# Tidying of semaphore declarations and long lines in the token, mixer, norm and FFN phases of a fused state-space and FFN tower, with one mixer semaphore renamed

A Trainium2 kernel in raw Bass, reviewed for correctness before it was run.

## The reference

~~~python
import numpy as np
import jax
import jax.numpy as jnp
def _softmax(x, axis=-1):
    return jax.nn.softmax(x, axis=axis)
def _gelu(x):
    return jax.nn.gelu(x, approximate=True)
def _silu(x):
    return jax.nn.silu(x)
def _sigmoid(x):
    return jax.nn.sigmoid(x)
def _layernorm(x, axis=-1, eps=1e-05):
    m = jnp.mean(x, axis=axis, keepdims=True)
    v = jnp.var(x, axis=axis, keepdims=True)
    return (x - m) / jnp.sqrt(v + eps)
def _scatter_add(tgt, idx, src, axis=0):
    return tgt.at[idx].add(src)
def _segment_sum(src, seg, n):
    return jax.ops.segment_sum(src, seg, n)
kernel_name = 'mk_vit_tower_postln_d1_tok_img2048_r4_60be21'
def setup_inputs(seed: int=0):
    np.random.seed(seed)
    _w = jnp.asarray
    def _rec_inputs():
        import jax
        import jax.numpy as jnp
        _rk = jax.random.key(seed)
        x = -0.00340659 + 1.00146 * jax.random.normal(jax.random.fold_in(_rk, 1), (8, 256, 64, 2), jnp.float32)
        return x
    x = _rec_inputs()
    def _L0_tok_setup():
        import jax, jax.numpy as jnp
        import numpy as np
        CH, H, N, N_SSM, SEQ_L = (1, 256, 64, 256, 512)
        def _kernel(C_ri, log_dt, B_ri, inv_A_real, A_imag, L):
            C = C_ri[..., 0] + 1j * C_ri[..., 1]
            B = B_ri[..., 0] + 1j * B_ri[..., 1]
            A = -jnp.exp(inv_A_real) + 1j * A_imag
            rep = log_dt.shape[0] // inv_A_real.shape[0]
            B = jnp.tile(B, (rep, 1))
            A = jnp.tile(A, (rep, 1))
            dt = jnp.exp(log_dt)
            dtA = A * dt[:, None]
            Ct = B[None] * C / (1.0 - dtA / 2) * dt[:, None]
            dA = (1.0 + dtA / 2) / (1.0 - dtA / 2)
            dA_log = jnp.log(dA)
            l = jnp.arange(L, dtype=jnp.float32)
            V = jnp.exp(dA_log[:, :, None] * l)
            K = 2.0 * jnp.einsum('chn,hnl->chl', Ct, V).real
            return K
        key = jax.random.key(seed)
        ks = jax.random.split(key, 5)
        return {'C_ri': jax.random.normal(ks[0], (CH, H, N, 2), dtype=jnp.float32), 'log_dt': jax.random.normal(ks[1], (H,), dtype=jnp.float32), 'B_ri': jax.random.normal(ks[2], (N_SSM, N, 2), dtype=jnp.float32), 'inv_A_real': jax.random.normal(ks[3], (N_SSM, N), dtype=jnp.float32), 'A_imag': jax.random.normal(ks[4], (N_SSM, N), dtype=jnp.float32), 'L': SEQ_L}
    _L0_tok_all = _L0_tok_setup()
    _L0_tok_in = {k: v for k, v in _L0_tok_all.items() if k in ('log_dt', 'B_ri', 'inv_A_real', 'A_imag')}
    del _L0_tok_all
    def _L0_attn_setup():
        import jax, jax.numpy as jnp
        import numpy as np
        B_, S_, E_ = (1, 512, 512)
        NH, P_, N_, G_, K_, CS = (64, 64, 128, 1, 4, 64)
        INTER = NH * P_
        CONV_DIM = INTER + 2 * G_ * N_
        PROJ = INTER + CONV_DIM + NH
        EPS = 1e-05
        def segsum(x):
            L = x.shape[-1]
            i = jnp.arange(L)
            strict = i[:, None] > i[None, :]
            X = jnp.where(strict, x[..., :, None], 0.0)
            S = jnp.cumsum(X, axis=-2)
            return jnp.where(i[:, None] >= i[None, :], S, -jnp.inf)
        key = jax.random.key(seed)
        ks = jax.random.split(key, 6)
        return {'input_states': jax.random.normal(ks[0], (B_, S_, E_), dtype=jnp.float32), 'mask': jnp.ones((B_, 1, S_), dtype=jnp.int32), 'W_in': jax.random.normal(ks[1], (PROJ, E_), dtype=jnp.float32) * 0.02, 'conv_w': jax.random.normal(ks[2], (CONV_DIM, K_), dtype=jnp.float32) * 0.2, 'conv_b': jnp.zeros((CONV_DIM,), dtype=jnp.float32), 'dt_bias': jnp.ones((NH,), dtype=jnp.float32), 'A_log': jnp.log(jnp.arange(1, NH + 1, dtype=jnp.float32)), 'D': jnp.ones((NH,), dtype=jnp.float32), 'norm_w': jnp.ones((INTER,), dtype=jnp.float32), 'W_out': jax.random.normal(ks[3], (E_, INTER), dtype=jnp.float32) * 0.02}
    _L0_attn_all = _L0_attn_setup()
    _L0_attn_in = {k: v for k, v in _L0_attn_all.items() if k in ('mask', 'W_in', 'conv_w', 'conv_b', 'dt_bias', 'A_log', 'D', 'norm_w', 'W_out')}
    del _L0_attn_all
    def _L0_ffn_setup():
        import jax, jax.numpy as jnp
        import numpy as np
        DIM_IN = 512
        DIM_HIDDEN = 2048
        key = jax.random.key(seed)
        k_x, k_g, k_u, k_d = jax.random.split(key, 4)
        s_in = 1.0 / np.sqrt(DIM_IN)
        s_hid = 1.0 / np.sqrt(DIM_HIDDEN)
        x = jax.random.normal(k_x, (4, 512, DIM_IN), dtype=jnp.float32)
        w_gate = jax.random.uniform(k_g, (DIM_HIDDEN, DIM_IN), jnp.float32, -s_in, s_in)
        w_up = jax.random.uniform(k_u, (DIM_HIDDEN, DIM_IN), jnp.float32, -s_in, s_in)
        w_down = jax.random.uniform(k_d, (DIM_IN, DIM_HIDDEN), jnp.float32, -s_hid, s_hid)
        return {'x': x, 'w_gate': w_gate, 'w_up': w_up, 'w_down': w_down}
    _L0_ffn_all = _L0_ffn_setup()
    _L0_ffn_in = {k: v for k, v in _L0_ffn_all.items() if k in ('w_gate', 'w_up', 'w_down')}
    del _L0_ffn_all
    return {'x': x, 'L0_tok_log_dt': _L0_tok_in['log_dt'], 'L0_tok_B_ri': _L0_tok_in['B_ri'], 'L0_tok_inv_A_real': _L0_tok_in['inv_A_real'], 'L0_tok_A_imag': _L0_tok_in['A_imag'], 'L0_attn_mask': _L0_attn_in['mask'], 'L0_attn_W_in': _L0_attn_in['W_in'], 'L0_attn_conv_w': _L0_attn_in['conv_w'], 'L0_attn_conv_b': _L0_attn_in['conv_b'], 'L0_attn_dt_bias': _L0_attn_in['dt_bias'], 'L0_attn_A_log': _L0_attn_in['A_log'], 'L0_attn_D': _L0_attn_in['D'], 'L0_attn_norm_w': _L0_attn_in['norm_w'], 'L0_attn_W_out': _L0_attn_in['W_out'], 'L0_ffn_w_gate': _L0_ffn_in['w_gate'], 'L0_ffn_w_up': _L0_ffn_in['w_up'], 'L0_ffn_w_down': _L0_ffn_in['w_down']}
def reference(x, L0_tok_log_dt, L0_tok_B_ri, L0_tok_inv_A_real, L0_tok_A_imag, L0_attn_mask, L0_attn_W_in, L0_attn_conv_w, L0_attn_conv_b, L0_attn_dt_bias, L0_attn_A_log, L0_attn_D, L0_attn_norm_w, L0_attn_W_out, L0_ffn_w_gate, L0_ffn_w_up, L0_ffn_w_down):
    import jax
    import jax.numpy as jnp
    def _L0_tok_ref(C_ri, log_dt, B_ri, inv_A_real, A_imag, L):
        import jax, jax.numpy as jnp
        import numpy as np
        CH, H, N, N_SSM, SEQ_L = (1, 256, 64, 256, 512)
        def _kernel(C_ri, log_dt, B_ri, inv_A_real, A_imag, L):
            C = C_ri[..., 0] + 1j * C_ri[..., 1]
            B = B_ri[..., 0] + 1j * B_ri[..., 1]
            A = -jnp.exp(inv_A_real) + 1j * A_imag
            rep = log_dt.shape[0] // inv_A_real.shape[0]
            B = jnp.tile(B, (rep, 1))
            A = jnp.tile(A, (rep, 1))
            dt = jnp.exp(log_dt)
            dtA = A * dt[:, None]
            Ct = B[None] * C / (1.0 - dtA / 2) * dt[:, None]
            dA = (1.0 + dtA / 2) / (1.0 - dtA / 2)
            dA_log = jnp.log(dA)
            l = jnp.arange(L, dtype=jnp.float32)
            V = jnp.exp(dA_log[:, :, None] * l)
            K = 2.0 * jnp.einsum('chn,hnl->chl', Ct, V).real
            return K
        return _kernel(C_ri, log_dt, B_ri, inv_A_real, A_imag, L)
    def _L0_attn_ref(input_states, mask, W_in, conv_w, conv_b, dt_bias, A_log, D, norm_w, W_out):
        import jax, jax.numpy as jnp
        import numpy as np
        B_, S_, E_ = (1, 512, 512)
        NH, P_, N_, G_, K_, CS = (64, 64, 128, 1, 4, 64)
        INTER = NH * P_
        CONV_DIM = INTER + 2 * G_ * N_
        PROJ = INTER + CONV_DIM + NH
        EPS = 1e-05
        def segsum(x):
            L = x.shape[-1]
            i = jnp.arange(L)
            strict = i[:, None] > i[None, :]
            X = jnp.where(strict, x[..., :, None], 0.0)
            S = jnp.cumsum(X, axis=-2)
            return jnp.where(i[:, None] >= i[None, :], S, -jnp.inf)
        B, S, E = input_states.shape
        proj = input_states @ W_in.T
        gate = proj[..., :INTER]
        h_BC = proj[..., INTER:INTER + CONV_DIM]
        dt = proj[..., INTER + CONV_DIM:]
        xpad = jnp.pad(h_BC, ((0, 0), (K_ - 1, 0), (0, 0)))
        conv = conv_b
        for i in range(K_):
            conv = conv + xpad[:, i:i + S, :] * conv_w[:, i]
        h_BC = jax.nn.silu(conv)
        hidden = h_BC[..., :INTER]
        Bm = h_BC[..., INTER:INTER + G_ * N_]
        Cm = h_BC[..., INTER + G_ * N_:]
        A = -jnp.exp(A_log)
        dt = jnp.clip(jax.nn.softplus(dt + dt_bias), 0.0)
        Hs = hidden.reshape(B, S, NH, P_).astype(jnp.float32)
        Bm = jnp.tile(Bm.reshape(B, S, G_, N_).astype(jnp.float32), (1, 1, NH // G_, 1))
        Cm = jnp.tile(Cm.reshape(B, S, G_, N_).astype(jnp.float32), (1, 1, NH // G_, 1))
        D_resid = D[None, None, :, None] * Hs
        Hdt = Hs * dt[..., None]
        At = A * dt
        C_ = S // CS
        Hc = Hdt.reshape(B, C_, CS, NH, P_)
        Ac = At.reshape(B, C_, CS, NH)
        Bc = Bm.reshape(B, C_, CS, NH, N_)
        Cc = Cm.reshape(B, C_, CS, NH, N_)
        Ap = jnp.transpose(Ac, (0, 3, 1, 2))
        A_cum = jnp.cumsum(Ap, axis=-1)
        L_tri = jnp.exp(segsum(Ap))
        Gm = jnp.einsum('bclhn,bcshn->bclsh', Cc, Bc)
        M = Gm * jnp.transpose(L_tri, (0, 2, 3, 4, 1))
        Yd = jnp.einsum('bclsh,bcshp->bclhp', M, Hc)
        decay = jnp.exp(A_cum[..., -1:] - A_cum)
        Bd = Bc * jnp.transpose(decay, (0, 2, 3, 1))[..., None]
        states = jnp.einsum('bclhn,bclhp->bchpn', Bd, Hc)
        Sd = jnp.transpose(jnp.exp(A_cum), (0, 2, 3, 1))
        Yoff = jnp.einsum('bclhn,bchpn->bclhp', Cc, states) * Sd[..., None]
        y = (Yd + Yoff).reshape(B, S, NH, P_) + D_resid
        y = y.reshape(B, S, INTER)
        yf = y.astype(jnp.float32) * jax.nn.silu(gate.astype(jnp.float32))
        var = jnp.mean(yf * yf, axis=-1, keepdims=True)
        yn = norm_w * (yf * jax.lax.rsqrt(var + EPS))
        return yn @ W_out.T
    def _L0_ffn_ref(x, w_gate, w_up, w_down):
        import jax, jax.numpy as jnp
        import numpy as np
        DIM_IN = 512
        DIM_HIDDEN = 2048
        gate = jnp.einsum('bsd,hd->bsh', x, w_gate)
        up = jnp.einsum('bsd,hd->bsh', x, w_up)
        gated = jax.nn.silu(gate) * up
        return jnp.einsum('bsh,dh->bsd', gated, w_down)
    h = _L0_tok_ref(x, L0_tok_log_dt, L0_tok_B_ri, L0_tok_inv_A_real, L0_tok_A_imag, 512)
    h = _layernorm(h + _L0_attn_ref(h, L0_attn_mask, L0_attn_W_in, L0_attn_conv_w, L0_attn_conv_b, L0_attn_dt_bias, L0_attn_A_log, L0_attn_D, L0_attn_norm_w, L0_attn_W_out), axis=-1)
    h = _layernorm(h + _L0_ffn_ref(h, L0_ffn_w_gate, L0_ffn_w_up, L0_ffn_w_down), axis=-1)
    return h
_drawn_inputs = setup_inputs
def setup_inputs(seed=0):
    import zlib
    import numpy as np
    out = dict(_drawn_inputs(seed))
    spreads = {'L0_attn_conv_b': (0.0, 0.1),
     'L0_attn_dt_bias': (1.0, 0.6),
     'L0_attn_D': (1.0, 0.2),
     'L0_attn_norm_w': (1.0, 0.2)}
    factors = {'L0_attn_A_log': 5.031}
    for name, (base, spread) in spreads.items():
        noise = np.random.default_rng([zlib.crc32(name.encode()), seed]).standard_normal(out[name].shape)
        drawn = base * np.exp(spread * noise) if base else spread * noise
        out[name] = jnp.asarray(drawn.astype(out[name].dtype))
    for name, factor in factors.items():
        out[name] = (out[name] * factor).astype(out[name].dtype)
    return out
~~~

## The kernel before

This version passed the check below.

Parts that the change does not touch are left out, as marked.

~~~python
from contextlib import ExitStack
import concourse.bass as bass
from concourse import mybir
F32 = mybir.dt.float32
F32R = mybir.dt.float32r
ALU = mybir.AluOpType
ACT = mybir.ActivationFunctionType
P = 128
NB, H, NS = 8, 256, 64
E = 512
TOK = NB * H
KE = E // P
INTER, HEADS, HD = 4096, 64, 64
NJ = INTER // P
TAPS = 4
CHUNK = 64
TBW = 512
NT = TOK // TBW
CP = TBW // P
TT = TOK // P
NM = 2048 // P
NPAR = 8
EPS = 1e-5
A_LO, A_HI, LB = 4, 4, 32
BCW = 2 * E + HEADS * KE
UNITS = NJ * NT
FUNITS = NM * NT
BODY = 8
# ... lines 29 to 53 left out
def phase_token(nc, d, g):
    with ExitStack() as ctx:
        def sb(name, shape, dt=F32):
            return ctx.enter_context(nc.sbuf_tensor(name, shape, dt))
        def sem(name):
            return ctx.enter_context(nc.semaphore(name))
        HH = H // 2
        GR = 16
        HG = GR // 2
        PAIRS = HH // GR
        QSTEPS = 6 * 5
        POW = 9
# ... lines 66 to 69 left out
        V = sb("V", [P, 2, HH, LB])
        Q = sb("Q", [P, 2, HH, A_LO, A_HI])
# ... lines 72 to 74 left out
        T = sb("T", [P, 4, 2, HG, A_LO * A_HI, NB])
        X2 = sb("X2", [P, 2, GR, A_HI, NB])
        Y = sb("Y", [P, 2, 4, P])
        W = lambda i: w[:, i, :]
        tv = T[:].rearrange("p s r h a c -> p (s r h a c)")[:, 0:HH * LB].rearrange("p (i n) -> p i n", i=2)
        ps = [ctx.enter_context(nc.psum_tensor(f"tok_ps{i}", [P, 4, P], F32)) for i in range(2)]
        pt = [ctx.enter_context(nc.psum_tensor(f"tok_pt{i}", [P, GR, LB], F32)) for i in range(2)]
# ... lines 82 to 119 left out
        def of_group(t, i, k):
            return t.rearrange("p k (c h) -> p k c h", c=NB)[:, :, :, bass.ds(tokens(i, k), GR)]
        def of_half_tokens(i, k):
            return bass.ds(i * GR + GR * (k // 2), GR)
        def of_half(i, k, half):
            return (bass.ds(tokens(i, k) + HG * half, HG), [P, HG, A_LO * A_HI, NB],
                    lambda r: Qs[:, k % 2, r, HG * half:HG * half + HG, :].unsqueeze(3))
        @block.sync
        def _(sp):
            for half in range(2):
                rows = slice(64 * half, 64 * half + 64)
                sp.dma_start(par[rows, 0, :], d["log_dt"][HH * half:HH * half + HH].partition_broadcast(64)).then_inc(s_in, 16)
            sp.dma_start(par[:, 1:5, :], d["tokpar"]).then_inc(s_in, 16)
            sp.dma_start(g.stage[:], d["w_bc"]).then_inc(s_bcw, 16)
            sp.dma_start(x[:], d["x"]).then_inc(s_inx, 16)
            sp.dma_start(g.ident[:], d["ident"]).then_inc(s_ident, 16)
        @block.scalar
        def _(act):
            act.wait_ge(s_in, 48)
            nc.scalar.activation(W(0), par[:, 0, :], ACT.Exp).then_inc(s_exp, 1)
            nc.scalar.activation(W(1), par[:, 1, :], ACT.Exp).then_inc(s_exp, 1)
            act.wait_ge(s_bcw, 16)
            nc.scalar.activation(g.w2hi[:], g.stage[:], ACT.Copy).then_inc(s_bchi, 1)
            def spread_q(i, k):
                n, slot = group(i, k), k % 2
                wait(act, s_T, n * 3 - 3)
                wait(act, s_Tp, n - 1)
                for rows in (slice(0, 64), slice(64, 128)):
                    nc.scalar.activation(Qs[rows, slot], Q[64 * slot:64 * slot + 64, :, of_half_tokens(i, k)].rearrange("p r h a b -> p r h (a b)"),
                                         ACT.Copy).then_inc(s_qs, 1)
            def spread_v(i, k):
                n, slot = group(i, k), k % 2
                wait(act, s_mm, n * 2 - 2)
                for rows, part, src, sign in ((slice(0, 64), 0, 0, 1.0), (slice(64, 128), 0, 1, -1.0),
                                              (slice(0, 64), 1, 1, -1.0), (slice(64, 128), 1, 0, -1.0)):
                    nc.scalar.activation(Vs[rows, slot, part], V[64 * slot:64 * slot + 64, src, of_half_tokens(i, k), :],
                                         ACT.Copy, scale=sign).then_inc(s_vs, 1)
            act.wait_ge(s_v, 1)
            act.wait_ge(s_q, QSTEPS)
            for k in range(2):
                spread_q(0, k)
            for k in range(2):
                spread_v(0, k)
            def step(i, k):
                n = group(i, k)
                if there(i, k + 2):
                    spread_q(i, k + 2)
                if there(i, k - 2):
                    act.wait_ge(s_x2, n - 1)
                    nc.scalar.activation(of_group(g.hhi[:], i, k - 2), X2[:, k % 2].rearrange("p h k c -> p k c h"),
                                         ACT.Copy).then_inc(s_hi, 1)
                if there(i, k):
                    act.wait_ge(s_mm, n * 2 + 2)
                    wait(act, s_tr, n - 1)
                    nc.scalar.activation(Y[:, k % 2], ps[k % 2][:], ACT.Copy).then_inc(s_y, 1)
                if there(i, k + 2):
                    spread_v(i, k + 2)
# ... lines 177 to 192 left out
        def _(pool):
            tt = nc.gpsimd.tensor_tensor
            pool.wait_ge(s_bchi, 1)
            tt(g.w2lo[:], g.stage[:], g.w2hi[:].bitcast(F32), ALU.subtract).then_inc(s_bclo, 1)
            pool.wait_ge(s_pow, 1)
            q = lambda lo, hi: (Q[:, 0, :, lo, hi], Q[:, 1, :, lo, hi])
# ... lines 199 to 338 left out
def phase_decays(nc, d, g):
    with ExitStack() as ctx:
        def sb(name, shape, dt=F32):
            return ctx.enter_context(nc.sbuf_tensor(name, shape, dt))
        def sem(name):
            return ctx.enter_context(nc.semaphore(name))
        whi, wlo = g.w2hi, g.w2lo
        par = sb("bc_par", [P, 2, NPAR])
        A = sb("dc_A", [P, HEADS])
# ... lines 348 to 354 left out
        BC = sb("BC", [P, 2, TOK])
        pd = [ctx.enter_context(nc.psum_tensor(f"pd{i}", [P, TBW], F32)) for i in range(2)]
        ph = [ctx.enter_context(nc.psum_tensor(f"pb{i}", [P, TBW], F32)) for i in range(2)]
        pm = [ctx.enter_context(nc.psum_tensor(f"pm{i}", [P, TT // 2, HEADS], F32)) for i in range(2)]
        pe_t = [ctx.enter_context(nc.psum_tensor(f"pet{i}", [P, TBW], F32)) for i in range(2)]
# ... lines 360 to 384 left out
        A_READY = 7
        PACKED = A_READY + 4
# ... lines 387 to 514 left out
        def _(pe):
# ... lines 516 to 536 left out
            for n in range(2):
                nc.tensor.matmul(pm[n][:].rearrange("p t h -> p (t h)"), msk[:, 0:P],
                                 t["a"][:, 8 * n:8 * n + 8, :].rearrange("p t h -> p (t h)"), start=True, stop=True).then_inc(s_pm, 1)
            pe.wait_ge(s_x, 7)
            for tb in range(NT):
                wait(pe, s_eT, tb - 1)
# ... lines 543 to 553 left out
def phase_mixer(nc, d, g):
    with ExitStack() as ctx:
        def sb(name, shape, dt=F32):
            return ctx.enter_context(nc.sbuf_tensor(name, shape, dt))
        def sem(name):
            return ctx.enter_context(nc.semaphore(name))
        def bank(name):
            return ctx.enter_context(nc.psum_tensor(name, [P, TBW], F32))
# ... lines 562 to 565 left out
        wost = sb("wost", [P, 2, E])
        wohi, wolo = [x[:, 0:2 * E].rearrange("p (m n) -> p m n", m=2) for x in (g.w2hi, g.w2lo)]
        dtz = sb("dtz_j", [P, 2, 2, NT, 2 * CP])
        raw = sb("raw", [P, 2, 3 + H])
        cv = sb("cv", [P, 2, H])
        hs = sb("hs", [P, 2, TBW])
        sg = sb("sg", [P, 2, TBW])
        Hdt = sb("Hdt", [P, 2, CP, 2, HD])
        dec = sb("dec", [P, 2, TBW])
        one = sb("one", [P, 2 * CP, CHUNK])
        Z = sb("Z", [P, 2, CP, CHUNK])
        M = sb("M", [P, 2, CP, 2, CHUNK])
        y = sb("y", [P, 2, TBW])
        ye = [sb(f"ye{i}", [P, NT, TBW], F32R) for i in range(2)]
        yo = [sb(f"yo{i}", [P, 2, TBW], F32R) for i in range(2)]
        sq = sb("sq", [P, TBW])
        ph = [bank(f"ph{i}") for i in range(2)]
        pg = [bank(f"pg{i}") for i in range(2)]
        tr, Yp = bank("tr"), bank("Yp")
        po = [bank(f"po{i}") for i in range(2)]
        s = {n: sem("mx_" + n) for n in (
            "w", "wo", "dtz", "dec0", "dec1", "init", "sqa0", "whi", "wlo", "par", "wohi", "wolo", "Ah", "Ag", "raw", "cv0",
            "conv", "hs", "sg", "tr", "Hdt", "one", "Z", "M", "Y", "y", "yhi", "ylo", "sq", "sqa", "po", "acc", "pat")}
        block = ctx.enter_context(nc.Block())
        flat = lambda x: x.rearrange("p c h -> p (c h)")
        def y_of(k, part):
            return ye[part][:, k % NT, :] if (k // NT) % 2 == 0 else yo[part][:, k % 2, :]
        def y_free(i, k):
            tb = k % NT
            pair = i if k >= 0 else i - 1
            return count(pair, 0, 2, 4 * tb - (12 if (k // NT) % 2 == 0 else 4))
        @block.sync
        def _(sp):
            def load_w(j):
                sp.dma_start(wst, d["w_mix"][bass.ds(j, 1)].rearrange("a p n -> (a p) n")).then_inc(s["w"], 16)
            def load_dtz(j, slot):
                sp.dma_start(dtz[:, slot].rearrange("p a t n -> p (a t n)"), d["dtz"][bass.ds(j, 1)].rearrange("a p n -> (a p) n")).then_inc(s["dtz"], 16)
            def load_wo(pair):
                sp.dma_start(wost[:], d["w_out"][bass.ds(pair, 1)].rearrange("a m p n -> p (a m) n")).then_inc(s["wo"], 16)
            def load_dec(j, tb, slot):
                for q in range(2):
                    sp.dma_start(dec[64 * q:64 * q + 64, slot, :],
                                 d["decay"][bass.ds(j, 1), q, tb].rearrange("a h n -> a (h n)").to_broadcast([64, TBW])).then_inc(s[f"dec{slot}"], 16)
            sp.dma_start(one[:, 0, :], d["eye64"]).then_inc(s["pat"], 16)
            load_dtz(0, 0)
            load_dec(0, 0, 0)
            load_wo(0)
            def step(i, k):
                done, j, next_j, before, landed, pair = values(sp, count(i, k), i * 2 + (k + 1) // NT, i * 2 + (k // NT + 1),
                                                               count(i, k - 1), count(i, k - 1, 4, 16), i + 1)
                if alive(i, k + 1, UNITS):
                    wait(sp, s["Z"], done)
                    load_dec(j, (k + 1) % NT, (k + 1) % 2)
                if k % NT == 0 and alive(i, k + NT, UNITS):
                    sp.wait_ge(s["whi"], next_j)
                    sp.wait_ge(s["wlo"], next_j)
                    sp.wait_ge(s["par"], next_j)
                    load_w(next_j)
                if k % NT == 1 and alive(i, k + NT, UNITS):
                    wait(sp, s["dtz"], landed)
                    wait(sp, s["Hdt"], before)
                    wait(sp, s["Z"], before)
                    load_dtz(next_j, (k // NT + 1) % 2)
                if k == 4 and alive(i, BODY, UNITS):
                    both = values(sp, i * 2 + 2)[0]
                    sp.wait_ge(s["wohi"], both)
                    sp.wait_ge(s["wolo"], both)
                    load_wo(pair)
            steps(sp, step, UNITS, 0)
        @block.scalar
        def _(act):
            def split_w(j, slot):
                wait(act, s["w"], j * 16)
                nc.scalar.activation(whi[:, slot], wst[:, 0:2 * E], ACT.Copy).then_inc(s["whi"], 1)
                nc.scalar.activation(par[:, slot], wst[:, 2 * E:], ACT.Copy).then_inc(s["par"], 1)
            split_w(0, 0)
            def step(i, k):
                u = k - 2
                if alive(i, u, UNITS):
                    wait(act, s["y"], count(i, u, 2, 2))
                    wait(act, s["po"], y_free(i, u))
                    nc.scalar.activation(y_of(u, 0), y[:, u % 2, :], ACT.Copy).then_inc(s["yhi"], 1)
                    wait(act, s["sqa"], count(i, u))
                    nc.scalar.activation(sq[:], y[:, u % 2, :], ACT.Square).then_inc(s["sq"], 1)
                if not alive(i, k, UNITS):
                    return
                wait(act, s["Ah"], count(i, k, 1, 1))
                wait(act, s["conv"], count(i, k, 3))
                if isinstance(i, int) and i == 0 and k == 0:
                    act.wait_ge(s["init"], 2)
                nc.scalar.activation(raw[:, :, 3:], ph[k % 2][:].rearrange("p (c h) -> p c h", c=2), ACT.Copy).then_inc(s["raw"], 1)
                wait(act, s["hs"], count(i, k))
                wait(act, s["par"], i * 2 + (k // NT + 1))
                nc.scalar.activation(flat(cv[:]), ph[k % 2][:], ACT.Identity, bias=par[:, k // NT, 4:5],
                                     scale=par[:, k // NT, 3:4]).then_inc(s["cv0"], 1)
                if k % NT == 1 and alive(i, k + NT, UNITS):
                    wait(act, s["Ag"], count(i, k - 1))
                    wait(act, s["y"], count(i, k - 1, 2))
                    split_w(i * 2 + (k // NT + 1), (k // NT + 1) % 2)
                if k in (2, 3):
                    act.wait_ge(s["wo"], i * 16 + 16)
                    wait(act, s["po"], count(i, 0, 2))
                    nc.scalar.activation(wohi[:, k - 2], wost[:, k - 2], ACT.Copy, scale=par[:, k - 2, 5:6]).then_inc(s["wohi"], 1)
                wait(act, s["conv"], count(i, k, 3, 3))
                wait(act, s["tr"], count(i, k, 1, -1))
                wait(act, s["y"], count(i, k, 2, -2))
                nc.scalar.activation(hs[:, k % 2, :], flat(cv[:]), ACT.Silu).then_inc(s["hs"], 1)
                wait(act, s["Ag"], count(i, k, 1, 1))
                nc.scalar.activation(sg[:, k % 2, :], pg[k % 2][:], ACT.Silu).then_inc(s["sg"], 1)
            steps(act, step, UNITS, 2)
        @block.vector
        def _(dve):
            tt = nc.vector.tensor_tensor
            stt = nc.vector.scalar_tensor_tensor
            nc.vector.memset(raw[:, :, 0:3], 0.0).then_inc(s["init"], 1)
            dve.wait_ge(s["whi"], 1)
            tt(wlo[:, 0], wst[:, 0:2 * E], whi[:, 0].bitcast(F32), ALU.subtract).then_inc(s["wlo"], 1)
            dve.wait_ge(s["pat"], 16)
            nc.vector.tensor_copy(one[:, 1:, :], one[:, 0:1, :].to_broadcast([P, 2 * CP - 1, CHUNK])).then_inc(s["init"], 1)
            dve.wait_ge(s["init"], 2)
            def step(i, k):
                v = k - 1
                if alive(i, v, UNITS):
                    jv = v // NT
                    dve.wait_ge(s["dtz"], (i * 32 + (16 * jv + 16)))
                    wait(dve, s["Z"], count(i, v))
                    nc.vector.tensor_copy(one[:, :, 0], dtz[:, jv % 2, 1, v % NT, :]).then_inc(s["one"], 1)
                    dve.wait_ge(s[f"dec{v % 2}"], count(i, v - v % 2, 16, 32))
                    wait(dve, s["M"], count(i, v, 2))
                    dve.wait_ge(s["one"], count(i, v, 1, 1))
                    nc.vector.tensor_tensor_scan(Z[:].rearrange("p h c l -> p (h c l)"), dec[:, v % 2, :],
                                                 one[:].rearrange("p n l -> p (n l)"), 0.0, ALU.mult, ALU.add).then_inc(s["Z"], 1)
                    dve.wait_ge(s["tr"], count(i, v, 1, 1))
                    wait(dve, s["Y"], count(i, v, 1, -1))
                    tt(Hdt[:, v % 2], tr[:].rearrange("p (c h d) -> p c h d", c=CP, h=2),
                       dtz[:, jv % 2, 0, v % NT, :].rearrange("p (h c) -> p c h", h=2).unsqueeze(3).to_broadcast([P, CP, 2, HD]),
                       ALU.mult).then_inc(s["Hdt"], 1)
                u = k - 2
                if alive(i, u, UNITS):
                    dve.wait_ge(s["yhi"], count(i, u, 1, 1))
                    wait(dve, s["po"], y_free(i, u))
                    tt(y_of(u, 1), y[:, u % 2, :], y_of(u, 0).bitcast(F32), ALU.subtract).then_inc(s["ylo"], 1)
                if alive(i, k, UNITS):
                    dve.wait_ge(s["raw"], count(i, k, 1, 1))
                    dve.wait_ge(s["cv0"], count(i, k, 1, 1))
                    for tap in range(3):
                        if tap:
                            dve.wait_ge(s["conv"], count(i, k, 3, tap))
                        stt(cv[:], raw[:, :, tap:tap + H], par[:, k // NT, tap:tap + 1], cv[:], ALU.mult, ALU.add).then_inc(s["conv"], 1)
                if k in (2, 3) and alive(i, k, UNITS):
                    dve.wait_ge(s["wohi"], i * 2 + (k - 1))
                    wait(dve, s["po"], count(i, 0, 2))
                    stt(wolo[:, k - 2], wost[:, k - 2], par[:, k - 2, 5:6], wohi[:, k - 2].bitcast(F32),
                        ALU.mult, ALU.subtract).then_inc(s["wolo"], 1)
                if alive(i, v, UNITS):
                    dve.wait_ge(s["Y"], count(i, v, 1, 1))
                    wait(dve, s["yhi"], count(i, v, 1, -1))
                    wait(dve, s["sq"], count(i, v, 1, -1))
                    wait(dve, s["ylo"], count(i, v, 1, -1))
                    stt(y[:, v % 2, :], hs[:, v % 2, :], par[:, (v // NT) % 2, 6:7], Yp[:], ALU.mult, ALU.add).then_inc(s["y"], 1)
                    dve.wait_ge(s["sg"], count(i, v, 1, 1))
                    dve.wait_ge(s["y"], count(i, v, 2, 1))
                    tt(y[:, v % 2, :], y[:, v % 2, :], sg[:, v % 2, :], ALU.mult).then_inc(s["y"], 1)
                if alive(i, u, UNITS) and (u // NT) % 2 == 1:
                    pair = i if u >= 0 else i - 1
                    for m in range(CP):
                        n = 4 * (u % NT) + m
                        dve.wait_ge(s["po"], count(pair, 0, 2, n + 1))
                        wait(dve, s["acc"], count(pair, 0, 2, n - 7))
                        tt(g.acc[:, n, :], g.acc[:, n, :], po[n % 2][:], ALU.add).then_inc(s["acc"], 1)
            steps(dve, step, UNITS, 2)
        @block.gpsimd
# ... lines 738 to 763 left out
        def _(pe):
# ... lines 765 to 768 left out
            def step(i, k):
# ... lines 770 to 777 left out
                if alive(i, v, UNITS):
                    pe.wait_ge(s["hs"], count(i, v, 1, 1))
                    wait(pe, s["Hdt"], count(i, v))
                    for c in range(CP):
                        mm = nc.tensor.transpose(tr[:, P * c:P * c + P], hs[:, v % 2, P * c:P * c + P], g.ident[:])
                    mm.then_inc(s["tr"], 1)
                if alive(i, k, UNITS):
                    wait(pe, s["sg"], count(i, k, 1, -1))
                    project(i, k, 1, pg[k % 2][:]).then_inc(s["Ag"], 1)
                if alive(i, v, UNITS):
                    pe.wait_ge(s["Hdt"], count(i, v, 1, 1))
                    pe.wait_ge(s["M"], count(i, v, 2, 2))
                    wait(pe, s["y"], count(i, v, 2, -1))
# ... lines 791 to 796 left out
                if alive(i, u, UNITS) and (u // NT) % 2 == 1:
                    pair = i if u >= 0 else i - 1
                    pe.wait_ge(s["yhi"], count(i, u, 1, 1))
                    pe.wait_ge(s["ylo"], count(i, u, 1, 1))
                    pe.wait_ge(s["wohi"], pair * 2 + 2)
                    pe.wait_ge(s["wolo"], pair * 2 + 2)
                    for m in range(CP):
                        n = 4 * (u % NT) + m
                        wait(pe, s["acc"], count(pair, 0, 2, n - 1))
                        mm = None
                        for tile in range(2):
                            kk = u - NT + NT * tile
                            cols = slice(P * m, P * m + P)
                            for a, b in ((0, wohi), (1, wohi), (0, wolo)):
                                mm = nc.tensor.matmul(po[n % 2][:], y_of(kk, a)[:, cols], b[:, tile, :],
                                                      start=(tile == 0 and a == 0 and b is wohi), stop=(tile == 1 and b is wolo))
                        mm.then_inc(s["po"], 1)
            steps(pe, step, UNITS, 2)
def inverse_root(eng, after, out, var, root, inv):
    after(eng.reciprocal(inv, root))
    after(eng.tensor_tensor(inv, inv, var, ALU.mult))
    after(eng.tensor_tensor(inv, inv, root, ALU.add))
    after(eng.tensor_scalar(inv, inv, 0.5, None, ALU.mult))
    after(eng.reciprocal(out, inv))
def phase_norm(nc, d, g):
    with ExitStack() as ctx:
        def sb(name, shape, dt=F32):
            return ctx.enter_context(nc.sbuf_tensor(name, shape, dt))
        def sem(name):
            return ctx.enter_context(nc.semaphore(name))
        ones = sb("nm_ones", [P, 2])
        hsum = sb("nm_hsum", [P, 8, KE, P])
        rvar, rroot, rinv, rrs = [sb("nm_r" + n, [P, TT]) for n in ("var", "root", "inv", "rs")]
        var, root, inv, rs, mrs = [sb("nm_" + n, [P, TT]) for n in ("var", "root", "inv", "rs", "mrs")]
        turned = sb("nm_turned", [P, 2, KE, P])
        st = sb("nm_st", [P, TT, 6])
        mv = sb("nm_mv", [P, TT, 2])
        pv = ctx.enter_context(nc.psum_tensor("nm_pv", [P, TT, 2], F32))
        ph = [ctx.enter_context(nc.psum_tensor(f"nm_h{i}", [P, E], F32)) for i in range(3)]
        pt = [ctx.enter_context(nc.psum_tensor(f"nm_t{i}", [P, KE, P], F32)) for i in range(4)]
        s_one, s_pv, s_rms, s_rroot, s_sum, s_h, s_x, s_st, s_mv, s_var, s_root, s_rs, s_c, s_n, s_t, s_hi, s_loe, s_loo, s_turned, s_stage, s_whi, s_wlo = [
            sem("nm_" + n) for n in ("one", "pv_s", "rms", "rroot_s", "sum", "h", "x", "st_s", "mv_s", "var_s", "root_s", "rs_s",
                                     "c", "n", "t", "hi", "lo_even", "lo_odd", "turned_s", "stage", "whi", "wlo")]
        block = ctx.enter_context(nc.Block())
        tile = lambda x, n: x[:, :, P * n:P * n + P]
        groups = TT // 4
        def ahead(grp):
            return range(4 * grp + 3 if grp else 0, min(4 * grp + 7, TT))
        @block.sync
        def _(sp):
            sp.dma_start(g.stage[:, 0:2 * E], d["w_ffn"][0]).then_inc(s_stage, 16)
            sp.wait_ge(s_stage, 16)
        @block.gpsimd
        def _(pool):
            def sums(grp):
                for n in range(4 * grp + 7 if grp else 0, min(4 * grp + 11, TT)):
                    wait(pool, s_h, n - 7)
                    nc.gpsimd.tensor_tensor(hsum[:, n % 8], tile(g.hhi, n).bitcast(F32), tile(g.hlo, n).bitcast(F32),
                                            ALU.add).then_inc(s_sum, 1)
            for grp in range(groups):
                sums(grp)
                for n in range(4 * grp + 1, 4 * grp + 4, 2):
                    pool.wait_ge(s_hi, n + 1)
                    pool.wait_ge(s_turned, (n + 1) // 2)
                    nc.gpsimd.tensor_tensor(tile(g.hlo, n), turned[:, n // 2 % 2], tile(g.hhi, n).bitcast(F32),
                                            ALU.subtract).then_inc(s_loo, 1)
        @block.tensor
        def _(pe):
            pe.wait_ge(s_one, 1)
            for n in range(TT):
                mm = nc.tensor.matmul(pv[:, n, :], g.sqa[:].rearrange("p t n -> p (t n)")[:, P * n:P * n + P], ones[:],
                                      start=True, stop=True)
            mm.then_inc(s_pv, 1)
            def old(grp):
                for n in ahead(grp):
                    pe.wait_ge(s_sum, n + 1)
                    wait(pe, s_x, n - 2)
                    for k in range(KE):
                        mm = nc.tensor.transpose(ph[n % 3][:, P * k:P * k + P], hsum[:, n % 8, k, :], g.ident[:])
                    mm.then_inc(s_h, 1)
            for grp in range(groups):
                old(grp)
                for n in range(4 * grp, 4 * grp + 4):
                    pe.wait_ge(s_n, n + 1)
                    wait(pe, s_hi, n - 3)
                    wait(pe, s_loe, (n - 4) // 2 + 1)
                    wait(pe, s_turned, (n - 3) // 2)
                    for k in range(KE):
                        mm = nc.tensor.transpose(pt[n % 4][:, k, :], g.acc[:, n, P * k:P * k + P], g.ident[:])
                    mm.then_inc(s_t, 1)
        @block.scalar
        def _(act):
            act.wait_ge(s_stage, 16)
            nc.scalar.activation(g.fhi[:, 0], g.stage[:, 0:2 * E], ACT.Copy).then_inc(s_whi, 1)
            act.wait_ge(s_rms, 1)
            nc.scalar.activation(rroot[:], rvar[:], ACT.Sqrt).then_inc(s_rroot, 1)
            for grp in range(groups):
                at = slice(4 * grp, 4 * grp + 4)
                act.wait_ge(s_var, grp + 1)
                nc.scalar.activation(root[:, at], var[:, at], ACT.Sqrt).then_inc(s_root, 1)
                act.wait_ge(s_rs, grp + 1)
# ... lines 898 to 907 left out
        def _(dve):
# ... lines 909 to 911 left out
            def after(ins):
                chain[0] += 1
                ins.then_inc(s_c, 1)
                dve.wait_ge(s_c, chain[0])
            nc.vector.memset(ones[:], 1.0).then_inc(s_one, 1)
            dve.wait_ge(s_whi, 1)
            nc.vector.tensor_tensor(g.flo[:, 0], g.stage[:, 0:2 * E], g.fhi[:, 0].bitcast(F32), ALU.subtract).then_inc(s_wlo, 1)
            dve.wait_ge(s_pv, 1)
            ts(rvar[:], pv[:, :, 0], 1.0 / INTER, EPS, ALU.mult, ALU.add).then_inc(s_rms, 1)
            dve.wait_ge(s_rms, 1)
            dve.wait_ge(s_rroot, 1)
            inverse_root(nc.vector, after, rrs[:], rvar[:], rroot[:], rinv[:])
            def low(grp):
                for n in range(4 * grp, 4 * grp + 4, 2):
                    dve.wait_ge(s_hi, n + 1)
                    nc.vector.tensor_tensor(tile(g.hlo, n), pt[n % 4][:], tile(g.hhi, n).bitcast(F32),
                                            ALU.subtract).then_inc(s_loe, 1)
            for grp in range(groups):
                at = slice(4 * grp, 4 * grp + 4)
                def stats(n):
                    dve.wait_ge(s_x, n + 1)
                    nc.vector.bn_stats(st[:, n, :], g.acc[:, n, :]).then_inc(s_st, 1)
                for n in range(4 * grp, 4 * grp + 4):
                    dve.wait_ge(s_h, n + 1)
                    stt(g.acc[:, n, :], g.acc[:, n, :], rrs[:, n:n + 1], ph[n % 3][:], ALU.mult, ALU.add).then_inc(s_x, 1)
                    if n % 4:
                        stats(n - 1)
                stats(4 * grp + 3)
                for n in range(4 * grp, 4 * grp + 4):
                    dve.wait_ge(s_st, n + 1)
                    nc.vector.bn_aggr(mv[:, n, :], st[:, n, :]).then_inc(s_mv, 1)
                dve.wait_ge(s_mv, 4 * grp + 4)
                ts(var[:, at], mv[:, at, 1], EPS, None, ALU.add).then_inc(s_var, 1)
                dve.wait_ge(s_var, grp + 1)
                dve.wait_ge(s_root, grp + 1)
                inverse_root(nc.vector, after, rs[:, at], var[:, at], root[:, at], inv[:, at])
                stt(mrs[:, at], mv[:, at, 0], -1.0, rs[:, at], ALU.mult, ALU.mult).then_inc(s_rs, 1)
                if grp:
                    low(grp - 1)
            low(groups - 1)
def phase_ffn(nc, d, g):
    with ExitStack() as ctx:
        def sb(name, shape, dt=F32):
            return ctx.enter_context(nc.sbuf_tensor(name, shape, dt))
        def sem(name):
            return ctx.enter_context(nc.semaphore(name))
        def bank(name):
            return ctx.enter_context(nc.psum_tensor(name, [P, TBW], F32))
        wst = g.stage[:, 0:2 * E]
        whi, wlo = g.fhi, g.flo
        wost = sb("f_wost", [P, 2, E])
        wohi, wolo = [x[:, 0:2 * E].rearrange("p (m n) -> p m n", m=2) for x in (g.w2hi, g.w2lo)]
        sg = sb("f_sg", [P, 2, TBW])
        y = sb("f_y", [P, 2, TBW])
        ye = [sb(f"f_ye{i}", [P, NT, TBW], F32R) for i in range(2)]
        yo = [sb(f"f_yo{i}", [P, 2, TBW], F32R) for i in range(2)]
        pg = [bank(f"f_pg{i}") for i in range(2)]
        pu = [bank(f"f_pu{i}") for i in range(2)]
        po = [bank(f"f_po{i}") for i in range(4)]
        s = {n: sem("ff_" + n) for n in ("w", "wo", "whi", "wlo", "wohi", "wolo", "Ag", "Au", "sg", "y", "yhi", "ylo", "po", "acc")}
        block = ctx.enter_context(nc.Block())
        def y_of(k, part):
            return ye[part][:, k % NT, :] if (k // NT) % 2 == 0 else yo[part][:, k % 2, :]
        def y_free(i, k):
            pair = i if k >= 0 else i - 1
            return count(pair, 0, 2, 4 * (k % NT) - (12 if (k // NT) % 2 == 0 else 4))
        @block.sync
        def _(sp):
            def load_w(m):
                sp.dma_start(wst, d["w_ffn"][bass.ds(m, 1)].rearrange("a p n -> (a p) n")).then_inc(s["w"], 16)
            def load_wo(pair):
                sp.dma_start(wost[:], d["w_down"][bass.ds(pair, 1)].rearrange("a m p n -> p (a m) n")).then_inc(s["wo"], 16)
            load_wo(0)
            def step(i, k):
                next_m, m, both, pair = values(sp, i * 2 + (k // NT + 1), i * 2 + k // NT, i * 2 + 2, i + 1)
                if k % NT == 0 and alive(i, k + NT, FUNITS):
                    wait(sp, s["whi"], m)
                    wait(sp, s["wlo"], m)
                    load_w(next_m)
                if k == 4 and alive(i, BODY, FUNITS):
                    sp.wait_ge(s["wohi"], both)
                    sp.wait_ge(s["wolo"], both)
                    load_wo(pair)
            steps(sp, step, FUNITS, 0)
        @block.scalar
        def _(act):
            def split_w(m, slot):
                act.wait_ge(s["w"], m * 16)
                nc.scalar.activation(whi[:, slot], wst, ACT.Copy).then_inc(s["whi"], 1)
            def step(i, k):
                u = k - 1
                if alive(i, u, FUNITS):
                    act.wait_ge(s["y"], count(i, u, 1, 1))
                    wait(act, s["po"], y_free(i, u))
                    nc.scalar.activation(y_of(u, 0), y[:, u % 2, :], ACT.Copy).then_inc(s["yhi"], 1)
                if not alive(i, k, FUNITS):
                    return
                if k % NT == 1 and alive(i, k + NT, FUNITS):
                    wait(act, s["Au"], count(i, k - 1))
                    split_w(i * 2 + (k // NT + 1), (k // NT + 1) % 2)
                if k in (2, 3):
                    act.wait_ge(s["wo"], i * 16 + 16)
                    wait(act, s["po"], count(i, 0, 2))
                    nc.scalar.activation(wohi[:, k - 2], wost[:, k - 2], ACT.Copy).then_inc(s["wohi"], 1)
                act.wait_ge(s["Ag"], count(i, k, 1, 1))
                wait(act, s["y"], count(i, k, 1, -1))
                nc.scalar.activation(sg[:, k % 2, :], pg[k % 2][:], ACT.Silu).then_inc(s["sg"], 1)
            steps(act, step, FUNITS, 2)
        @block.vector
        def _(dve):
            tt = nc.vector.tensor_tensor
            def step(i, k):
                v = k - 1
                if alive(i, v, FUNITS):
                    dve.wait_ge(s["yhi"], count(i, v, 1, 1))
                    wait(dve, s["po"], y_free(i, v))
                    tt(y_of(v, 1), y[:, v % 2, :], y_of(v, 0).bitcast(F32), ALU.subtract).then_inc(s["ylo"], 1)
# ... lines 1029 to 1089 left out
def phase_out(nc, d, g, out):
    with ExitStack() as ctx:
        def sb(name, shape, dt=F32):
            return ctx.enter_context(nc.sbuf_tensor(name, shape, dt))
        def sem(name):
            return ctx.enter_context(nc.semaphore(name))
# ... lines 1096 to 1139 left out
def build(nc, d, out):
    with ExitStack() as ctx:
        g = Shared()
        def shared(stack, name, shape, dt=F32):
            return stack.enter_context(nc.sbuf_tensor(name, shape, dt))
# ... lines 1145 to 1161 left out
def kernel(**inputs):
# ... lines 1163 to 1185 left out
    arrays = {
# ... lines 1187 to 1191 left out
        "eye64": np.tile(np.eye(CHUNK, dtype=np.float32), (2, 1)),
# ... lines 1193 to 1204 left out
    d = {n: nc.dram_tensor("in_" + n, v.shape, F32, kind="ExternalInput").ap() for n, v in arrays.items()}
    d["decay"] = nc.dram_tensor("decay", (NJ, 2, NT, 2, CP * CHUNK), F32, kind="Internal").ap()
    d["dtz"] = nc.dram_tensor("dtz", (NJ, P, 2 * NT * 2 * CP), F32, kind="Internal").ap()
    out = nc.dram_tensor("out0", (NB, H, E), F32, kind="ExternalOutput").ap()
# ... lines 1209 to 1212 left out
~~~

## The change

The edit makes the phase code easier to read without changing what the engines execute. Semaphore lists in the mixer and FFN phases are grouped by the stage they serve, and the long unpacking in the norm phase becomes short grouped assignments. The mixer semaphore for the load of the 64-wide identity pattern takes the name `eye`, after the tensor it guards. Two long expressions, in `spread_q` and `load_dtz`, are split over lines.

~~~diff
--- before.py
+++ after.py
@@ -144,10 +144,10 @@
                 n, slot = group(i, k), k % 2
                 wait(act, s_T, n * 3 - 3)
                 wait(act, s_Tp, n - 1)
                 for rows in (slice(0, 64), slice(64, 128)):
-                    nc.scalar.activation(Qs[rows, slot], Q[64 * slot:64 * slot + 64, :, of_half_tokens(i, k)].rearrange("p r h a b -> p r h (a b)"),
-                                         ACT.Copy).then_inc(s_qs, 1)
+                    q = Q[64 * slot:64 * slot + 64, :, of_half_tokens(i, k)]
+                    nc.scalar.activation(Qs[rows, slot], q.rearrange("p r h a b -> p r h (a b)"), ACT.Copy).then_inc(s_qs, 1)
             def spread_v(i, k):
                 n, slot = group(i, k), k % 2
                 wait(act, s_mm, n * 2 - 2)
                 for rows, part, src, sign in ((slice(0, 64), 0, 0, 1.0), (slice(64, 128), 0, 1, -1.0),
@@ -583,10 +583,19 @@
         pg = [bank(f"pg{i}") for i in range(2)]
         tr, Yp = bank("tr"), bank("Yp")
         po = [bank(f"po{i}") for i in range(2)]
         s = {n: sem("mx_" + n) for n in (
-            "w", "wo", "dtz", "dec0", "dec1", "init", "sqa0", "whi", "wlo", "par", "wohi", "wolo", "Ah", "Ag", "raw", "cv0",
-            "conv", "hs", "sg", "tr", "Hdt", "one", "Z", "M", "Y", "y", "yhi", "ylo", "sq", "sqa", "po", "acc", "pat")}
+            "w", "wo", "dtz", "dec0", "dec1", "eye",
+            "init", "sqa0",
+            "whi", "wlo", "par", "wohi", "wolo",
+            "Ah", "Ag",
+            "raw", "cv0", "conv",
+            "hs", "sg",
+            "tr", "Hdt",
+            "one", "Z", "M",
+            "Y", "y", "yhi", "ylo",
+            "sq", "sqa",
+            "po", "acc")}
         block = ctx.enter_context(nc.Block())
         flat = lambda x: x.rearrange("p c h -> p (c h)")
         def y_of(k, part):
             return ye[part][:, k % NT, :] if (k // NT) % 2 == 0 else yo[part][:, k % 2, :]
@@ -598,16 +607,17 @@
         def _(sp):
             def load_w(j):
                 sp.dma_start(wst, d["w_mix"][bass.ds(j, 1)].rearrange("a p n -> (a p) n")).then_inc(s["w"], 16)
             def load_dtz(j, slot):
-                sp.dma_start(dtz[:, slot].rearrange("p a t n -> p (a t n)"), d["dtz"][bass.ds(j, 1)].rearrange("a p n -> (a p) n")).then_inc(s["dtz"], 16)
+                sp.dma_start(dtz[:, slot].rearrange("p a t n -> p (a t n)"),
+                             d["dtz"][bass.ds(j, 1)].rearrange("a p n -> (a p) n")).then_inc(s["dtz"], 16)
             def load_wo(pair):
                 sp.dma_start(wost[:], d["w_out"][bass.ds(pair, 1)].rearrange("a m p n -> p (a m) n")).then_inc(s["wo"], 16)
             def load_dec(j, tb, slot):
                 for q in range(2):
                     sp.dma_start(dec[64 * q:64 * q + 64, slot, :],
                                  d["decay"][bass.ds(j, 1), q, tb].rearrange("a h n -> a (h n)").to_broadcast([64, TBW])).then_inc(s[f"dec{slot}"], 16)
-            sp.dma_start(one[:, 0, :], d["eye64"]).then_inc(s["pat"], 16)
+            sp.dma_start(one[:, 0, :], d["eye64"]).then_inc(s["eye"], 16)
             load_dtz(0, 0)
             load_dec(0, 0, 0)
             load_wo(0)
             def step(i, k):
@@ -679,9 +689,9 @@
             stt = nc.vector.scalar_tensor_tensor
             nc.vector.memset(raw[:, :, 0:3], 0.0).then_inc(s["init"], 1)
             dve.wait_ge(s["whi"], 1)
             tt(wlo[:, 0], wst[:, 0:2 * E], whi[:, 0].bitcast(F32), ALU.subtract).then_inc(s["wlo"], 1)
-            dve.wait_ge(s["pat"], 16)
+            dve.wait_ge(s["eye"], 16)
             nc.vector.tensor_copy(one[:, 1:, :], one[:, 0:1, :].to_broadcast([P, 2 * CP - 1, CHUNK])).then_inc(s["init"], 1)
             dve.wait_ge(s["init"], 2)
             def step(i, k):
                 v = k - 1
@@ -833,11 +843,18 @@
         mv = sb("nm_mv", [P, TT, 2])
         pv = ctx.enter_context(nc.psum_tensor("nm_pv", [P, TT, 2], F32))
         ph = [ctx.enter_context(nc.psum_tensor(f"nm_h{i}", [P, E], F32)) for i in range(3)]
         pt = [ctx.enter_context(nc.psum_tensor(f"nm_t{i}", [P, KE, P], F32)) for i in range(4)]
-        s_one, s_pv, s_rms, s_rroot, s_sum, s_h, s_x, s_st, s_mv, s_var, s_root, s_rs, s_c, s_n, s_t, s_hi, s_loe, s_loo, s_turned, s_stage, s_whi, s_wlo = [
-            sem("nm_" + n) for n in ("one", "pv_s", "rms", "rroot_s", "sum", "h", "x", "st_s", "mv_s", "var_s", "root_s", "rs_s",
-                                     "c", "n", "t", "hi", "lo_even", "lo_odd", "turned_s", "stage", "whi", "wlo")]
+        s_one = sem("nm_one")
+        s_pv = sem("nm_pv_s")
+        s_rms, s_rroot = sem("nm_rms"), sem("nm_rroot_s")
+        s_sum, s_h, s_x = sem("nm_sum"), sem("nm_h"), sem("nm_x")
+        s_st, s_mv = sem("nm_st_s"), sem("nm_mv_s")
+        s_var, s_root, s_rs = sem("nm_var_s"), sem("nm_root_s"), sem("nm_rs_s")
+        s_c = sem("nm_c")
+        s_n, s_t = sem("nm_n"), sem("nm_t")
+        s_hi, s_loe, s_loo, s_turned = sem("nm_hi"), sem("nm_lo_even"), sem("nm_lo_odd"), sem("nm_turned_s")
+        s_stage, s_whi, s_wlo = sem("nm_stage"), sem("nm_whi"), sem("nm_wlo")
         block = ctx.enter_context(nc.Block())
         tile = lambda x, n: x[:, :, P * n:P * n + P]
         groups = TT // 4
         def ahead(grp):
@@ -967,9 +984,13 @@
         yo = [sb(f"f_yo{i}", [P, 2, TBW], F32R) for i in range(2)]
         pg = [bank(f"f_pg{i}") for i in range(2)]
         pu = [bank(f"f_pu{i}") for i in range(2)]
         po = [bank(f"f_po{i}") for i in range(4)]
-        s = {n: sem("ff_" + n) for n in ("w", "wo", "whi", "wlo", "wohi", "wolo", "Ag", "Au", "sg", "y", "yhi", "ylo", "po", "acc")}
+        s = {n: sem("ff_" + n) for n in (
+            "w", "wo", "whi", "wlo", "wohi", "wolo",
+            "Ag", "Au",
+            "sg", "y", "yhi", "ylo",
+            "po", "acc")}
         block = ctx.enter_context(nc.Block())
         def y_of(k, part):
             return ye[part][:, k % NT, :] if (k // NT) % 2 == 0 else yo[part][:, k % 2, :]
         def y_free(i, k):
~~~

## The check

The check is the build for the chip, then a run in the instruction-level simulator with its race detector on. The run must end, and the outputs must be finite and agree with the reference within bounds. The ways it can end:

A. it passes
B. a data race: two accesses to the same memory (SBUF, PSUM or DRAM) that nothing orders, a PSUM bank conflict among them
C. a semaphore race: a wait that different increments can meet, or an increment or clear that is not ordered with a wait and can change what the wait sees
D. deadlock or hang: instructions wait on each other for ever, whether the build finds the cycle, the simulator stops, or the run times out
E. NaN or inf turns up in an output or on the way
F. wrong values: finite, but they differ from the reference by more than the check allows
G. a read of memory that was never written or still holds another tile's data, or an access out of bounds
H. the build refuses the kernel: no space, an operand or instruction that the hardware rules do not allow, or a check of the builder such as low-precision accumulation
I. the chip stops the program with an error

## The review, before the run

No operand, wait value or instruction order changes on purpose. The faults to look for are a lost or swapped semaphore, a stale name, a captured variable, or an effect of allocating semaphores in another order.

**Mixer dictionary.** The old list has 33 names. The new one has w, wo, dtz, dec0, dec1, eye (6), init, sqa0 (8), whi, wlo, par, wohi, wolo (13), Ah, Ag (15), raw, cv0, conv (18), hs, sg (20), tr, Hdt (22), one, Z, M (25), Y, y, yhi, ylo (29), sq, sqa (31), po, acc (33). Only `pat` is gone and only `eye` is new. Every `s[...]` key in the shown scalar, vector, sync and tensor code is in the list, including the computed `s[f"dec{slot}"]`.

**The renamed semaphore.** One producer: `sp.dma_start(one[:, 0, :], d["eye64"]).then_inc(s["eye"], 16)`, issued once before the steps. One consumer: `dve.wait_ge(s["eye"], 16)`, ahead of the `tensor_copy` that broadcasts `one[:, 0:1, :]`. The full 16 is awaited and no other DMA shares the semaphore, so the data has landed. A leftover `s["pat"]` would raise a KeyError at build. The shown code has none. The hidden Pool body would have little reason to use it, because `one` is written and read on the vector engine after this load.

**What follows the load.** `init` receives one increment from the `raw` memset and one from the copy. The vector engine waits for 2 before the first write of `one[:, :, 0]`, and the scalar engine waits for 2 before its first write to `raw`. This is unchanged.

**Norm phase.** Old unpacking paired by position: one, pv_s, rms, rroot_s, sum, h, x, st_s, mv_s, var_s, root_s, rs_s, c, n, t, hi, lo_even, lo_odd, turned_s, stage, whi, wlo, which makes 22. The new lines create the same 22 in the same order. The easy swaps are right: `s_loe` takes `nm_lo_even`, `s_loo` takes `nm_lo_odd`, `s_st` and `s_mv` keep their order, and `s_root` and `s_rroot` stay distinct.

**FFN phase.** The 14 names are the same and in the same order.

**`spread_q`.** The new local `q` is the same slice of `Q`, rearranged by the same pattern. It is assigned inside `spread_q`, so the Pool block's `q = lambda lo, hi: ...` lives in another function and is not hidden. It is used immediately in its own loop trip, so no late binding arises. There are still two increments of `s_qs` per call.

**`load_dtz`.** The arguments and the increment of 16 are the same. The waits `i * 32 + (16 * jv + 16)` still match two loads per body of 8 units.

**Allocation order.** `eye` is now sixth, where `pat` was last, so physical numbers from `init` to `acc` move by one. The mixer still asks for 33, so the limit of 256 per core is no nearer. Phases already open and close their own semaphores and mix DMA and compute uses, and the previous version passed. A shift by one would matter only if a hard-coded number or an uncleared semaphore existed, and nothing shown suggests a hard-coded number.

**Data hazards.** No buffer, PSUM bank or wait threshold differs. Slot reuse in `dec`, `dtz`, `raw`, `y` and `po` is ordered by the same expressions as before.

**Numerics and layouts.** No arithmetic, dtype or access pattern changes.

The place that deserves the least trust is the rename, since the mixer's Pool block is not shown, followed by the renumbering of the mixer's semaphores.

A 95%, B 0.5%, C 1%, D 1%, E 0.3%, F 0.5%, G 0.2%, H 1.3%, I 0.2%.

Forecast: A

## The result

The version passed the check.

## Which parts matter

Each of these was run through the same check:

- the change without its part at lines 602 to 602 (from `sp.dma_start(dtz[:, slot].rearrange("p a t n -> p (a t n)"), d["dtz"][`) of the kernel before: passed the check
- the change without its part at lines 837 to 971 (from `s_one, s_pv, s_rms, s_rroot, s_sum, s_h, s_x, s_st, s_mv, s_var, s_roo`) of the kernel before: passed the check

## Why

The change passes because it alters names, line breaks and the place of one semaphore in its list but leaves instructions, operands, wait values and increments alone.

**The rename is closed at both ends.** `sp.dma_start(one[:, 0, :], d["eye64"]).then_inc(s["eye"], 16)` raises the semaphore once. `dve.wait_ge(s["eye"], 16)` stands before the `tensor_copy` that reads `one[:, 0:1, :]`. No other shown DMA raises it, so 16 can only mean that this load has landed.

A stale `s["pat"]` at either place would have raised a KeyError while the kernel was built. The full version built, so no stale key was looked up anywhere, including in the mixer's Pool block, whose body is not shown. A lower threshold would have been a quieter slip. The Trainium skill, "DMA: Bandwidth & Descriptors", says that only the full 16 means all data has landed, so a wait of 1 could let the copy read stale or unwritten bytes (not run).

**The mixer list is complete.** Both lists hold 33 names: `pat` leaves, `eye` enters, and the other 32 stay. Leaving one out by mistake would again have been a KeyError at its first use.

**The norm phase still has 22 separate semaphores.** Each variable gets its own `sem(...)` call. The string is shown only as a name, so exchanging two strings should not alter the ordering. Binding two variables to one semaphore could.

Suppose `s_loe` and `s_loo` were one semaphore. Before transposing tile 4 into `pt[0]`, the tensor engine runs `wait(pe, s_loe, (n - 4) // 2 + 1)`, which is a wait for 1. The Pool subtraction for tile 1 could supply that 1 while the vector engine had still to read `pt[0]` in `low(0)`. That would be a wait that the wrong increment can meet, and a race on `pt[0]` (not run).

**The FFN list keeps its 14 names in the same order.** Only the line breaks differ.

**`spread_q` still issues the same activation.** The local `q` is the old slice of `Q` and is consumed by the next statement of the same trip. It is local to `spread_q`, so the Pool block's `q = lambda lo, hi: ...` is untouched. Each call still raises `s_qs` twice.

**`load_dtz` keeps its operands and its 16.** With `NT` = 4 and `BODY` = 8, one body consumes two loads. The wait `i * 32 + (16 * jv + 16)` asks for 16 and then 32 in the first body, as before.

**What the runs decide.** The whole change passed. It also passed without the `load_dtz` part, and without the part from the norm semaphores to the FFN list. So neither part is needed for the others to work, and the norm and FFN lists pass in old and new form alike. No run left out the rename or the `spread_q` split alone, so those rest on the full pass and the reading above.

**What stays open.** How the builder numbers semaphores is not shown. If it numbers them in creation order, `init` through `acc` move by one place. The passing run shows only that this does no harm here.

## On a chip

The edit gives no shown reason for the chip to differ from the version before. If semaphores are numbered in creation order, some mixer ones move to other physical numbers, and the DMA page of the Trainium skill asks that a DMA's semaphore be 0 at first use. Nothing shown tells how the kernel or runtime guarantees that zero on a chip.

## The review in hindsight

The forecast was right. The deciding step was to count both mixer lists to 33, see that only `pat` and `eye` differ, and then match the one producer of `eye` with its one consumer at 16. Pairing the 22 norm names one by one closed the other large rewrite.

Two statements need a note. "The easy swaps are right" is true, but may be read to say that giving `s_loe` the string `nm_lo_odd` would be a fault. Every use goes through the variable, so such a swap should only mislabel the semaphore. The slip worth hunting was two variables sharing one semaphore, or one left unbound.

The clause "physical numbers from `init` to `acc` move by one" is stated as a fact, but nothing shown says that numbers follow the order of creation. Neither point changes the forecast.

## What to carry to other kernels

When a change regroups semaphore declarations, compare the old and new sets name by name, and check that each variable still has a semaphore of its own. The label matters less than two uses sharing one counter. A new order may change physical numbers, so check whether anything relies on them. For a renamed DMA semaphore, find every producer and every consumer, and check that the wait still asks for the full 16 of every DMA it counts.
